# A change to a kernel

A Trainium2 kernel in raw Bass for eight cores. Each change is traced through the code before it is run; then its result is given, and at the end why.

## The inputs

From the reference program:

~~~python
kernel_name = 'mk_seq_postln_d1_jaxref_1024_d3841e'
def setup_inputs(seed: int = 0):
    np.random.seed(seed)
    _w = jnp.asarray
    def _L0_attn_setup():
        import jax, jax.numpy as jnp
        import numpy as np
        import math
        B, T, C = (2, 2048, 1024)
        H = 16
        D = C // H
        def alibi_slopes(n_heads):
            start = 2.0 ** (-2.0 ** (-(math.log2(n_heads) - 3)))
            return jnp.asarray([start * start ** i for i in range(n_heads)], dtype=jnp.float32)
        key = jax.random.key(seed)
        ks = jax.random.split(key, 6)
        x = jax.random.normal(ks[0], (B, T, C), dtype=jnp.float32)
        W_attn = jax.random.normal(ks[1], (C, 3 * C), dtype=jnp.float32) * 0.02
        b_attn = jnp.zeros((3 * C,), dtype=jnp.float32)
        W_proj = jax.random.normal(ks[2], (C, C), dtype=jnp.float32) * 0.02
        b_proj = jnp.zeros((C,), dtype=jnp.float32)
        temperature = jnp.ones((1,), dtype=jnp.float32) * 2.0
        return {'x': x, 'W_attn': W_attn, 'b_attn': b_attn, 'W_proj': W_proj, 'b_proj': b_proj, 'temperature': temperature}
    _L0_attn_in = _L0_attn_setup()
    def _L0_ffn_setup():
        import jax, jax.numpy as jnp
        import numpy as np
        D_IN, D_HID = (1024, 4096)
        def _ternary(key, shape):
            return jax.random.randint(key, shape, -1, 2).astype(jnp.float32)
        def _tlin(x, w, s):
            return jnp.einsum('bsi,oi->bso', x, w) * s
        key = jax.random.key(seed)
        ks = jax.random.split(key, 12)
        inv = lambda fan: 1.0 / np.sqrt(fan).astype(np.float32)
        return {'x': jax.random.normal(ks[0], (4, 2048, D_IN), dtype=jnp.float32), 'w1_w': _ternary(ks[1], (D_HID, D_IN)), 'w1_s': jax.random.uniform(ks[2], (D_HID,), dtype=jnp.float32) * inv(D_IN), 'w2_w': _ternary(ks[3], (D_HID, D_IN)), 'w2_s': jax.random.uniform(ks[4], (D_HID,), dtype=jnp.float32) * inv(D_IN), 'h1_w': _ternary(ks[5], (D_HID, D_HID)), 'h1_s': jax.random.uniform(ks[6], (D_HID,), dtype=jnp.float32) * inv(D_HID), 'h2_w': _ternary(ks[7], (D_HID, D_HID)), 'h2_s': jax.random.uniform(ks[8], (D_HID,), dtype=jnp.float32) * inv(D_HID), 'w3_w': _ternary(ks[9], (D_IN, D_HID)), 'w3_s': jax.random.uniform(ks[10], (D_IN,), dtype=jnp.float32) * inv(D_HID)}
    _L0_ffn_in = _L0_ffn_setup()
    _d = {
        "L0_attn_x": _L0_attn_in["x"],
        "L0_attn_W_attn": _L0_attn_in["W_attn"],
        "L0_attn_b_attn": _L0_attn_in["b_attn"],
        "L0_attn_W_proj": _L0_attn_in["W_proj"],
        "L0_attn_b_proj": _L0_attn_in["b_proj"],
        "L0_attn_temperature": _L0_attn_in["temperature"],
        "L0_ffn_w1_w": _L0_ffn_in["w1_w"],
        "L0_ffn_w1_s": _L0_ffn_in["w1_s"],
        "L0_ffn_w2_w": _L0_ffn_in["w2_w"],
        "L0_ffn_w2_s": _L0_ffn_in["w2_s"],
        "L0_ffn_h1_w": _L0_ffn_in["h1_w"],
        "L0_ffn_h1_s": _L0_ffn_in["h1_s"],
        "L0_ffn_h2_w": _L0_ffn_in["h2_w"],
        "L0_ffn_h2_s": _L0_ffn_in["h2_s"],
        "L0_ffn_w3_w": _L0_ffn_in["w3_w"],
        "L0_ffn_w3_s": _L0_ffn_in["w3_s"],
    }
    _x0 = _d["L0_attn_x"]
    _d["L0_attn_x"] = jax.random.normal(jax.random.fold_in(jax.random.key(seed), 1), (4, 4096, 1024), dtype=_x0.dtype)
    del _x0
    return _d
~~~

## The kernel

This version passes the check below. Parts that the changes do not touch are left out, as marked.

~~~python
import math
import contextlib
import numpy as np
import ml_dtypes
import concourse.bass as bass
# ... lines 6 to 11 stand in the diff
ACT = mybir.ActivationFunctionType
bf16 = ml_dtypes.bfloat16
B, T, C, H, D, HID = 4, 4096, 1024, 16, 64, 4096
NT = 2048
# ... lines 16 to 22 stand in the diff
KB = 1024
KR = 72
# ... lines 25 to 44 left out
def _score_items():
    items = []
    for J in range(4):
# ... lines 48 to 54 left out
        items += [(J, i == 0, i == len(todo) - 1, p) for i, p in enumerate(todo)]
# ... lines 56 to 59 left out
N2 = len(P2)
P2END = [n for n in range(N2) if P2[n][2]]
# ... lines 62 to 76 stand in the diff
    nc = bass.Bass("TRN2", target_bir_lowering=False)
    def inp(name, shape, dtype=F32):
        return nc.dram_tensor(name, list(shape), dtype, kind="ExternalInput")
    def scratch(name, shape, dtype):
        return nc.dram_tensor(name, list(shape), dtype, kind="Internal")
    xt = inp("xt", [8, 128, 8, 512])
    x_own = inp("x_own", [NT, C])
    wt = inp("wt", [6, 128, 8, 512])
    b_attn = inp("b_attn", [3 * C])
    wpt = inp("wpt", [128, 8, C])
    b_proj = inp("b_proj", [C])
    temp = inp("temperature", [1])
    w12t = inp("w12t", [16, 128, 4, 8, 128])
    h1t = inp("h1t", [32, 128, 32, 128])
    h2t = inp("h2t", [32, 128, 32, 128])
    w3t = inp("w3t", [8, 128, 4, C])
    w3s = inp("w3s", [C])
# ... lines 94 to 97 left out
    krows = inp("krows", [H, 8, T], BF16)
    qrows = inp("qrows", [8, NT], BF16)
# ... lines 100 to 112 stand in the diff
    sbc = at("sbc", [128, 1], F32, 1280)
    tmp_bc = at("tmp_bc", [128, 2], F32, 1312)
# ... lines 115 to 117 left out
    Mcols = at("Mcols", [128, 16, 4], F32, 1440)
    Mbf = at("Mbf", [128, 16], BF16, 1696)
# ... lines 120 to 158 stand in the diff
        return where[:, 1024 * at_:1024 * at_ + 1024]
    S = {nm: ctx.enter_context(nc.semaphore(nm)) for nm in SEM_NAMES}
    def meet(e, n, plain=False):
        (e.nop() if plain else e.drain()).then_inc(S["bar"], 1)
        e.wait_ge(S["bar"], 5 * n)
    def tensor_program(e):
        for n, (kind, j) in enumerate(BLOCKS):
            for r in range(8):
# ... lines 167 to 171 left out
                for c in range(8):
# ... lines 173 to 177 left out
                    if kind == "V":
                        if c == 0 and j == 0 and r < 2:
                            e.wait_ge(S[f"lw{2 + r}"], DMA)
                        mm = e.matmul(bank(r), x_fm[:, c, 512 * j + 128 * (r // 2):512 * j + 128 * (r // 2) + 128],
# ... lines 182 to 190 left out
        def maxima(h, i):
            Qs, Ks = Qh[h % NSLOT], Kh[h % NSLOT]
            jb = N1 * h + i
            b0 = 4 + 2 * (jb % 2)
# ... lines 195 to 198 left out
            if i < N1 - 1:
                j, _, _, pieces = P1[i]
                for off, kt, n, tr in pieces:
                    mm = e.matmul(psum[0:128, 512 * b0 + off:512 * b0 + off + 128 * n], Qs[0:KR, 128 * j:128 * j + 128],
                                  Ks[0:KR, 128 * kt:128 * (kt + n)], start=True, stop=tr is None)
                    if tr is not None:
                        mm = e.matmul(psum[0:128, 512 * b0 + tr:512 * b0 + tr + 128], id_bf[:], tri_sb[:, 0, :],
                                      start=False, stop=True)
            else:
                e.wait_ge(S["mbf"], h + 1)
                mm = e.transpose(psum_bf[0:16, 1024 * b0:1024 * b0 + 128], Mbf[:], id_bf[:])
            mm.then_inc(S["p1mm"], 1)
        def values(h, i):
            J, first, last, pieces = P2[i]
            idx = N2 * h + i
# ... lines 214 to 221 stand in the diff
        def scores(h, i):
            Qs, Ks = Qh[h % NSLOT], Kh[h % NSLOT]
            J, _, _, pieces = P2[i]
            idx = N2 * h + i
            if i == 0:
                e.wait_ge(S["mdma"], DMA * (h + 1))
            if idx >= 3:
                e.wait_ge(S["ex"], idx - 2)
            for off, kt, q0, nq, tr in pieces:
                mm = e.matmul(bank(idx % 3, off=off, n=nq), Ks[0:KR, 128 * kt:128 * kt + 128],
                              Qs[0:KR, 512 * J + q0:512 * J + q0 + nq], start=True, stop=not tr)
                if tr:
# ... lines 234 to 239 stand in the diff
            for i in range(N2):
                scores(h, i)
# ... lines 242 to 298 stand in the diff
                for o in range(32):
                    n = 80 * p + 16 + 32 * li + o
                    q = 32 * (2 * p + li) + o
                    e.wait_ge(S[f"wr{n % NRING}"], DMA * (n // NRING + 1))
                    for ts_ in range(2):
# ... lines 304 to 313 stand in the diff
                            elif o == 0:
                                e.wait_ge(S["gel"], 2 * (64 * p + c) + ts_ + 1)
                            src = (a_buf[:, c, 512 * ts_:512 * ts_ + 512] if li == 0
                                   else b_buf[:, ts_, c, :])
                            mm = e.matmul(bank(k % 8), wring[n % NRING][:, c, :], src,
                                          start=(c == 0), stop=(c == 31))
                        mm.then_inc(S["hmm"], 1)
            for c in range(32):
# ... lines 322 to 324 left out
                for q in range(4):
                    for nh in range(2):
                        if c == 0:
                            e.wait_ge(S["gel"], 128 * (p + 1) - 7 + 2 * q + nh)
                        mm = e.matmul(bank(2 * q + nh), a_buf[:, c, 128 * q:128 * q + 128],
                                      w3_rows(p, c)[:, 512 * nh:512 * nh + 512],
                                      start=(c == 0), stop=(c == 31))
                    if c == 31:
                        mm.then_inc(S["w3mm"], 1)
            for q in range(4):
                e.wait_ge(S["za2"], 2 * (8 * p + q) + 2)
                for nh in range(2):
                    for c in range(32):
                        mm = e.matmul(bank(2 * q + nh), a_buf[:, c, 512 + 128 * q:512 + 128 * q + 128],
                                      w3_rows(p, c)[:, 512 * nh:512 * nh + 512],
# ... lines 340 to 345 stand in the diff
        e.reciprocal(sbc[:], tmp_bc[:, 1:2]).then_inc(S["sbcr"], 1)
        e.wait_ge(S["sbcr"], 2)
        e.tensor_scalar_mul(bq_s[:], bq_f[:], sbc[:, 0:1]).then_inc(S["sbcr"], 1)
        e.memset(V_sb[:, :, :, 64:65], 1.0).then_inc(S["one"], 1)
# ... lines 350 to 359 left out
        def row_max(h, i):
            jb = N1 * h + i
            b0 = 4 + 2 * (jb % 2)
# ... lines 363 to 376 left out
            else:
                if h >= 1:
                    e.wait_ge(S["mdma"], DMA * h)
                e.tensor_copy(Mst[:], psum_bf[0:16, 1024 * b0:1024 * b0 + 128]).then_inc(S["p1mx"], 1)
        def recip(n):
            e.wait_ge(S[f"rs{n % 2}"], DMA * (n // 2 + 1))
# ... lines 383 to 448 stand in the diff
                tt = 8 * p + q8
                z = x2r[tt % 3]
                e.wait_ge(S[f"sx{tt % 3}"], DMA * (tt // 3 + 1))
                e.wait_ge(S["w3mm"], tt + 1)
                for nh in range(2):
                    sl_ = slice(512 * nh, 512 * nh + 512)
                    e.scalar_tensor_tensor(silu_t[:, nh, :], bank(2 * (q8 % 4) + nh), 1.0, w3s_bc[:, sl_],
                                           ALU.mult, ALU.mult).then_inc(S["za2"], 1)
                for nh in range(2):
                    sl_ = slice(512 * nh, 512 * nh + 512)
                    e.wait_ge(S["za2"], 2 * tt + nh + 1)
                    e.tensor_tensor(z[:, sl_], z[:, sl_], silu_t[:, nh, :], ALU.add).then_inc(S["sc3"], 1)
                for nh in range(2):
                    sl_ = slice(512 * nh, 512 * nh + 512)
# ... lines 463 to 483 stand in the diff
        for i, n in enumerate(KQ):
            if i >= 2:
                e.wait_ge(S[f"stK{i % 2}"], DMA * (i // 2))
            for r in range(8):
                e.wait_ge(S["a_mm"], 8 * n + r + 1)
                if BLOCKS[n][0] == "K":
                    e.activation(kst[i % 2][:, r, :], bank(r), ACT.Identity,
                                 bias=bk_sb[:, r:r + 1], scale=1.0).then_inc(S["a_kq"], 1)
                else:
                    e.activation(kst[i % 2][:, r, :], bank(r), ACT.Identity,
# ... lines 494 to 504 stand in the diff
                width = sum(p[3] for p in P2[i][3])
                e.wait_ge(S["p2mm"], idx + 1)
                if idx >= NPT:
                    e.wait_ge(S["pv"], idx - NPT + 1)
                e.activation(PT[idx % NPT][:, 0:width], bank(idx % 3, n=width), ACT.Exp).then_inc(S["ex"], 1)
                if i == 1 and h >= 1:
                    y_out(4 * h - 1)
# ... lines 512 to 547 stand in the diff
                    for ts_ in range(2):
                        k = 2 * q + ts_
                        e.wait_ge(S["hmm"], k + 1)
# ... lines 551 to 560 stand in the diff
        def load_w(m, c0=0, c1=8):
            e.dma_start(out=Wa[:, m, c0:c1, :], in_=wt[m, :, c0:c1, :]).then_inc(S[f"lw{m}"], DMA)
# ... lines 563 to 578 left out
        def load_head(h):
            s = h % NSLOT
            if h >= NSLOT:
                e.wait_ge(S["p2mm"], N2 * (h - NSLOT + 1))
            rows = slice(64 * (h % 2), 64 * (h % 2) + 64)
            e.dma_start(out=Kh[s][0:64, :], in_=K_scr[h // 2, rows, :]).then_inc(S[f"sl{s}"], DMA)
# ... lines 585 to 626 stand in the diff
                                in_=w3t[c4].rearrange("q c m -> q (c m)")).then_inc(S[f"wq{c4}"], DMA)
# ... lines 628 to 631 left out
    def sync_program(e):
# ... lines 633 to 638 left out
        e.dma_start(out=bv_bc[:], in_=b_attn[None, 2 * C:3 * C].broadcast_to([128, C])).then_inc(S["bvl"], DMA)
        for i, n in enumerate(KQ):
# ... lines 641 to 643 left out
            e.dma_start(out=dst.rearrange("o p m -> p o m"), in_=kst[i % 2][:]).then_inc(S[f"stK{i % 2}"], DMA)
# ... lines 645 to 713 stand in the diff
        for tt in range(16):
            e.wait_ge(S["ob"], tt + 1)
            e.dma_start(out=out_h[128 * tt:128 * tt + 128, :], in_=x2r[tt % 3][:]).then_inc(S[f"out{tt % 3}"], DMA)
            if tt + 3 < 16:
                e.wait_ge(S[f"out{tt % 3}"], DMA * (tt // 3 + 1))
                e.dma_start(out=x2r[tt % 3][:], in_=x2_scr[128 * (tt + 3):128 * (tt + 3) + 128, :]).then_inc(S[f"sx{tt % 3}"], DMA)
# ... lines 720 to 748 left out
    for J in range(4):
# ... lines 750 to 761 left out
    both = np.stack([_tiles(w1), _tiles(w2)], axis=1)
# ... lines 763 to 781 left out
        "w12t": _tiles_w12(np.asarray(L0_ffn_w1_w, np.float32), np.asarray(L0_ffn_w2_w, np.float32)),
        "h1t": _tiles(np.asarray(L0_ffn_h1_w, np.float32)),
        "h2t": _tiles(np.asarray(L0_ffn_h2_w, np.float32)),
# ... lines 785 to 796 left out
    rows = [_rank_rows(0), _rank_rows(1)]
    in_maps = []
    for c in range(8):
        b, half = c // 2, c % 2
        xo = np.concatenate([x[b, 256 * g:256 * g + 256, :] for s in (half, 1 - half) for g in SUBS[s]], axis=0)
# ... lines 802 to 809 left out
        b, half = c // 2, c % 2
# ... lines 811 to 815 left out
~~~

## The check

Each version is built for the chip and then run in the instruction-level simulator with its race detector on. The run must end, and the outputs must be finite and agree with the reference within bounds. A version can fail by a data race, a semaphore race, a deadlock, NaN or inf, wrong values, a read of memory that it has not written, or a refusal by the build. The simulator fills memory that was never written with NaN and refuses most reads of bytes that still belong to an earlier tile.

## Change 1, to the kernel above

~~~diff
--- before.py
+++ after.py
@@ -6,6 +6,7 @@
 import concourse.mybir as mybir
 from concourse.bass_utils import run_bass_kernel_spmd
 F32 = mybir.dt.float32
+I32 = mybir.dt.int32
 BF16 = mybir.dt.bfloat16
 AX = mybir.AxisListType
 ALU = mybir.AluOpType
@@ -16,7 +17,7 @@
 SUBS = ([0, 3, 4, 7, 8, 11, 12, 15], [1, 2, 5, 6, 9, 10, 13, 14])
 NEG = -1.0e30
 NEG_ROW = -1.0e9
-NSLOT = 4
+NSLOT = 3
 NRING = 3
 NPT = 4
 DMA = 16
@@ -62,15 +63,15 @@
 def _jobs_at(i):
     done = [n for n in range(N1 - 1) if 3 * n // 2 == i]
     return done + ([N1 - 1] if i == N2 - 8 else [])
+CPOS = [26 + 6 * tt for tt in range(8)]
 SEM_NAMES = [
     "bar", "cst", "bvl", "sbcr", "one",
     "a_mm", "a_kq", "a_vv", "stK0", "stK1",
     "mset", "p1mm", "p1mx", "mbf", "mdma",
-    "p2mm", "ex", "pv", "yev", "rcp", "vw0", "vw1", "rs0", "rs1", "yw0", "yw1", "yw2", "wpl",
-    "yt0", "yt1", "xo0", "xo1", "yn", "xbd", "pj", "za", "st", "ln", "lns", "x2d", "x2b", "tr", "fm",
-    "xs0", "xs1", "xs2",
+    "p2mm", "ex", "pv", "yev", "rcp", "vw0", "vw1", "rs0", "rs1", "rb0", "rb1", "yn", "wpl", "bpl",
+    "zl0", "zl1", "zl2", "xbd", "pj", "za", "st", "ln", "x2d", "x2b", "tr", "fm", "xs0", "xs1", "xs2",
     "w3sl", "g1mm", "g2mm", "sil", "glu", "hmm", "gel", "w3mm", "sc3", "za2", "st2",
-    "lnd", "lnds", "ob", "out0", "out1", "out2", "sx0", "sx1", "sx2",
+    "lnd", "ob", "out0", "out1", "out2", "sx0", "sx1", "sx2",
 ] + [f"lx{j}" for j in range(8)] + [f"lw{n}" for n in range(6)] + [f"sl{i}" for i in range(NSLOT)] \
   + [f"wr{i}" for i in range(NRING)] + [f"wq{c}" for c in range(8)]
 def _build():
@@ -100,13 +101,12 @@
     out_h = nc.dram_tensor("out", [NT, C], F32, kind="ExternalOutput")
     K_scr = scratch("K_scr", [8, 128, T], BF16)
     Q_scr = scratch("Q_scr", [8, 128, NT], BF16)
-    y_scr = scratch("y_scr", [8, 128, NT], F32)
     vec_scr = scratch("vec_scr", [16, NT], F32)
     x2_scr = scratch("x2_scr", [NT, C], F32)
     ctx = contextlib.ExitStack()
     def at(name, shape, dtype, offset):
         return nc.alloc_sbuf_tensor_at(name, list(shape), dtype, offset=BASE + offset)
-    BASE = 16896
+    BASE = 16512
     id_bf = at("id_bf", [128, 128], BF16, 0)
     tri_sb = at("tri_sb", [128, 2, 128], BF16, 256)
     scales = at("scales", [128, 4, 32], F32, 768)
@@ -120,39 +120,36 @@
     Mst = at("Mst", [16, 128], BF16, 1728)
     rs = [at(f"rs{i}", [128, 4], F32, 1984 + 32 * i) for i in range(2)]
     rc = [at(f"rc{i}", [128, 4], F32, 2048 + 32 * i) for i in range(2)]
-    lnst = at("lnst", [128, 2, 12], F32, 2112)
-    lnmv = at("lnmv", [128, 2, 2], F32, 2208)
-    lnw = at("lnw", [128, 6, 2], F32, 2240)
-    lnq = at("lnq", [128, 24], F32, 2304)
-    V_sb = at("V_sb", [128, 32, 16, 65], BF16, 3 * KB)
-    x_fm = at("x_fm", [128, 8, T], BF16, 71 * KB)
-    Wa = at("Wa", [128, 6, 8, 512], BF16, 135 * KB)
-    kst = [at(f"kst{i}", [128, 8, 512], BF16, (183 + 8 * i) * KB) for i in range(2)]
-    bv_bc = at("bv_bc", [128, C], F32, 199 * KB)
-    Kh = [at(f"Kh{i}", [KR, T], BF16, (71 + 12 * i) * KB) for i in range(NSLOT)]
-    Qh = [at(f"Qh{i}", [KR, NT], BF16, (79 + 12 * i) * KB) for i in range(NSLOT)]
-    PT = [at(f"PT{i}", [128, 512], BF16, (119 + i) * KB) for i in range(NPT)]
-    yst = [at(f"yst{i}", [65, 512], F32, (123 + 2 * i) * KB) for i in range(3)]
-    Wp_sb = at("Wp_sb", [128, 8, C], BF16, 163 * KB)
-    bproj = at("bproj", [128, C], F32, 179 * KB)
-    yt = [at(f"yt{i}", [128, 8, 256], F32, (3 + 8 * i) * KB) for i in range(2)]
-    rt = [at(f"rt{i}", [128, 8, 256], F32, (19 + 8 * i) * KB) for i in range(2)]
-    y_n = [at(f"y_n{i}", [128, 8, 256], BF16, (35 + 4 * i) * KB) for i in range(2)]
-    xb = [at(f"xb{i}", [128, 2, C], F32, (43 + 8 * i) * KB) for i in range(2)]
-    zb = [at(f"z{i}", [128, 2, C], F32, (59 + 8 * i) * KB) for i in range(3)]
-    x2bf = [at(f"x2bf{i}", [128, 2, C], BF16, (83 + 4 * i) * KB) for i in range(2)]
-    a_buf = at("a_buf", [128, 32, 1024], BF16, 3 * KB)
-    b_buf = at("b_buf", [128, 2, 32, 512], BF16, 67 * KB)
-    x2f = at("x2f", [128, 2, 8, 1024], BF16, 131 * KB)
-    x2r = [at(f"x2r{i}", [128, C], F32, (163 + 4 * i) * KB) for i in range(3)]
-    silu_t = at("silu_t", [128, 2, 512], F32, 175 * KB)
-    w3s_bc = at("w3s_bc", [128, C], F32, 179 * KB)
-    wring = [at(f"wring{i}", [128, 32, 128], BF16, (183 + 8 * i) * KB) for i in range(NRING)]
+    lnc = at("lnc", [128, 24], F32, 2112)
+    lnq = at("lnq", [128, 24], F32, 2208)
+    V_sb = at("V_sb", [128, 32, 16, 65], BF16, 2560)
+    x_fm = at("x_fm", [128, 8, T], BF16, 69120)
+    Wa = at("Wa", [128, 6, 8, 512], BF16, 69120 + 64 * KB)
+    kst = [at(f"kst{i}", [128, 8, 512], BF16, 69120 + (112 + 8 * i) * KB) for i in range(2)]
+    bv_bc = at("bv_bc", [128, C], F32, 69120 + 128 * KB)
+    y_n = at("y_n", [128, 8, NT], BF16, 69120)
+    Kh = [at(f"Kh{i}", [KR, T], BF16, 69120 + (32 + 12 * i) * KB) for i in range(NSLOT)]
+    Qh = [at(f"Qh{i}", [KR, NT], BF16, 69120 + (40 + 12 * i) * KB) for i in range(NSLOT)]
+    zb = [at(f"z{i}", [128, C], F32, 69120 + (44 + 4 * i) * KB) for i in range(3)]
+    x2bf = [at(f"x2bf{i}", [128, C], BF16, 69120 + (56 + 2 * i) * KB) for i in range(2)]
+    bproj = at("bproj", [128, C], F32, 69120 + 60 * KB)
+    PT = [at(f"PT{i}", [128, 512], BF16, 69120 + (80 + i) * KB) for i in range(NPT)]
+    yst = [at(f"yst{i}", [128, 512], F32, 69120 + (84 + 2 * i) * KB) for i in range(3)]
+    rb = [at(f"rb{i}", [128, 512], F32, 69120 + (90 + 2 * i) * KB) for i in range(2)]
+    Wp_sb = at("Wp_sb", [128, 8, C], BF16, 69120 + 96 * KB)
+    a_buf = at("a_buf", [128, 32, 1024], BF16, 2560)
+    b_buf = at("b_buf", [128, 2, 32, 512], BF16, 69120)
+    x2f = [at(f"x2f{p}", [128, 8, 1024], BF16, 69120 + (64 + 16 * p) * KB) for p in range(2)]
+    x2r = [at(f"x2r{i}", [128, C], F32, 69120 + (96 + 4 * i) * KB) for i in range(3)]
+    w3s_bc = at("w3s_bc", [128, C], F32, 69120 + 108 * KB)
+    silu_t = at("silu_t", [128, 2, 512], F32, 69120 + 112 * KB)
+    wring = [at(f"wring{i}", [128, 32, 128], BF16, 69120 + (116 + 8 * i) * KB) for i in range(NRING)]
+    V_flat = V_sb.rearrange("p k h c -> p k (h c)")
     psum = ctx.enter_context(nc.psum_tensor("ps", [128, 4096], F32))
     psum_bf = psum.bitcast(BF16)
     def bank(i, p0=0, p1=128, off=0, n=512):
         return psum[p0:p1, 512 * i + off:512 * i + off + n]
-    w3_early = [x2f[:, p].rearrange("q c m -> q (c m)") for p in range(2)]
+    w3_early = [x2f[p].rearrange("q c m -> q (c m)") for p in range(2)]
     w3_late = b_buf.rearrange("q s c m -> q (s c m)")
     def w3_rows(p, c):
         where, at_ = (w3_early[p], c) if c < 8 else (w3_late, c - 8)
@@ -214,8 +211,9 @@
             e.wait_ge(S["ex"], idx + 1)
             if first and 4 * h + J >= 1:
                 e.wait_ge(S["yev"], 4 * h + J)
+            cols, rows = (slice(65 * h - 64, 65 * h + 64), 128) if h % 2 else (slice(65 * h, 65 * h + 65), 65)
             for n, (off, kt, q0, nq, _) in enumerate(pieces):
-                mm = e.matmul(bank(3, p1=65, off=q0, n=nq), V_sb[:, kt, h, :],
+                mm = e.matmul(bank(3, p1=rows, off=q0, n=nq), V_flat[:, kt, cols],
                               PT[idx % NPT][:, off:off + nq],
                               start=first and n == 0, stop=last and n == len(pieces) - 1)
             mm.then_inc(S["pv"], 1)
@@ -234,6 +232,25 @@
                     mm = e.matmul(bank(idx % 3, off=off, n=128), id_bf[:], tri_sb[:, 1, :],
                                   start=False, stop=True)
             mm.then_inc(S["p2mm"], 1)
+        def project(tt):
+            e.wait_ge(S["yn"], 4 * (H - 1) + tt // 4 + 1)
+            if tt == 0:
+                e.wait_ge(S["wpl"], DMA)
+            for nh in range(2):
+                if tt >= 1:
+                    e.wait_ge(S["za"], 2 * (tt - 1) + nh + 1)
+                for c in range(8):
+                    mm = e.matmul(bank(5 + nh), y_n[:, c, 128 * tt:128 * tt + 128],
+                                  Wp_sb[:, c, 512 * nh:512 * nh + 512], start=(c == 0), stop=(c == 7))
+                mm.then_inc(S["pj"], 1)
+        def transposes(tt):
+            e.wait_ge(S["x2b"], tt + 1)
+            if tt >= 1:
+                e.wait_ge(S["fm"], tt)
+            for c in range(8):
+                mm = e.transpose(psum_bf[0:128, 1024 * 7 + 128 * c:1024 * 7 + 128 * c + 128],
+                                 x2bf[tt % 2][:, 128 * c:128 * c + 128], id_bf[:])
+            mm.then_inc(S["tr"], 1)
         for i in range(N1):
             maxima(0, i)
         for h in range(H):
@@ -242,57 +259,53 @@
                 if h + 1 < H:
                     for n in _jobs_at(i):
                         maxima(h + 1, n)
+                elif i in CPOS:
+                    tt = CPOS.index(i)
+                    project(tt)
+                    if tt >= 2:
+                        transposes(tt - 2)
                 if i >= 2:
                     values(h, i - 2)
                 elif h >= 1:
                     values(h - 1, N2 - 2 + i)
         values(H - 1, N2 - 2)
         values(H - 1, N2 - 1)
-        meet(e, 2)
-        e.wait_ge(S["wpl"], 2 * DMA)
-        for g in range(10):
-            if g < 8:
-                e.wait_ge(S["yn"], g + 1)
-                for tt in (2 * g, 2 * g + 1):
-                    for nh in range(2):
-                        if tt >= 3:
-                            e.wait_ge(S["za"], 2 * (tt - 3) + nh + 1)
-                        for c in range(8):
-                            mm = e.matmul(bank(2 * (tt % 3) + nh), y_n[g % 2][:, c, 128 * (tt % 2):128 * (tt % 2) + 128],
-                                          Wp_sb[:, c, 512 * nh:512 * nh + 512], start=(c == 0), stop=(c == 7))
-                        mm.then_inc(S["pj"], 1)
-            if g >= 2:
-                for u in (2 * g - 4, 2 * g - 3):
-                    e.wait_ge(S["x2b"], u + 1)
-                    if u >= 2:
-                        e.wait_ge(S["fm"], u - 1)
-                    for c in range(8):
-                        mm = e.transpose(psum_bf[0:128, 1024 * (6 + u % 2) + 128 * c:1024 * (6 + u % 2) + 128 * c + 128],
-                                         x2bf[u // 2 % 2][:, u % 2, 128 * c:128 * c + 128], id_bf[:])
-                    mm.then_inc(S["tr"], 1)
-        meet(e, 3)
+        def unit_free(p, u):
+            if p == 0 and u >= 5:
+                e.wait_ge(S["glu" if (u - 5) % 2 else "sil"], (u - 5) // 2 + 1)
+            elif p == 0 and u == 3:
+                e.wait_ge(S["yev"], 4 * H)
+            elif p == 1 and u >= 8:
+                e.wait_ge(S["glu" if u % 2 else "sil"], 64 + (u - 8) // 2 + 1)
+            elif p == 1:
+                e.wait_ge(S["za2"], 2 * (4 + u // 2) + 2)
         for p in range(2):
+            nb = 8 if p else 5
             for o in range(32):
                 n = 80 * p + o // 2
                 if o % 2 == 0:
                     e.wait_ge(S[f"wr{n % NRING}"], DMA * (n // NRING + 1))
                 for ts_ in range(2):
-                    k = 2 * (32 * p + o) + ts_
-                    b0 = 2 * (k % 4)
-                    if k % 64 >= 4:
-                        e.wait_ge(S["sil"], k - 3)
-                    elif p == 1:
-                        e.wait_ge(S["za2"], 2 * (4 + k % 64) + 2)
+                    k = 2 * o + ts_
+                    if p == 0 and k % 3 == 0 and k < 24:
+                        project(8 + k // 3)
+                    if p == 0 and k == 1:
+                        transposes(6)
+                        transposes(7)
+                    if p == 0 and k % 3 == 2 and 5 <= k < 27:
+                        transposes(7 + k // 3)
+                    if o == 0:
+                        e.wait_ge(S["fm"], 8 * p + 4 * ts_ + 4)
+                    unit_free(p, 2 * k)
                     for c in range(8):
-                        mm = e.matmul(bank(b0), wring[n % NRING][:, 16 * (o % 2) + c, :],
-                                      x2f[:, p, c, 512 * ts_:512 * ts_ + 512],
+                        mm = e.matmul(bank(2 * k % nb), wring[n % NRING][:, 16 * (o % 2) + c, :],
+                                      x2f[p][:, c, 512 * ts_:512 * ts_ + 512],
                                       start=(c == 0), stop=(c == 7))
                     mm.then_inc(S["g1mm"], 1)
-                    if k % 64 >= 4:
-                        e.wait_ge(S["glu"], k - 3)
+                    unit_free(p, 2 * k + 1)
                     for c in range(8):
-                        mm = e.matmul(bank(b0 + 1), wring[n % NRING][:, 16 * (o % 2) + 8 + c, :],
-                                      x2f[:, p, c, 512 * ts_:512 * ts_ + 512],
+                        mm = e.matmul(bank((2 * k + 1) % nb), wring[n % NRING][:, 16 * (o % 2) + 8 + c, :],
+                                      x2f[p][:, c, 512 * ts_:512 * ts_ + 512],
                                       start=(c == 0), stop=(c == 7))
                     mm.then_inc(S["g2mm"], 1)
             for li in range(2):
@@ -304,10 +317,13 @@
                         k = 2 * q + ts_
                         if k % 128 >= 8:
                             e.wait_ge(S["gel"], k - 7)
-                        elif k % 2 == 0:
-                            e.wait_ge(S["sil"], 64 * (p + 1) - 3 + (k % 128) // 2)
+                        elif p == 0 and k == 7:
+                            e.wait_ge(S["fm"], 16)
+                        elif p == 0 and k >= 5:
+                            e.wait_ge(S["za"], 32)
                         else:
-                            e.wait_ge(S["glu"], 64 * (p + 1) - 3 + (k % 128) // 2)
+                            u = 127 - (2 - k) % 5 if p == 0 else 120 + k % 128
+                            e.wait_ge(S["glu" if u % 2 else "sil"], 64 * p + u // 2 + 1)
                         for c in range(32):
                             if o == 0 and li == 0:
                                 e.wait_ge(S["glu"], 2 * (32 * p + c) + ts_ + 1)
@@ -340,6 +356,24 @@
                                       start=(c == 0), stop=(c == 31))
                 mm.then_inc(S["w3mm"], 1)
     def vector_program(e):
+        lnc_i, lnq_i = lnc.bitcast(I32), lnq.bitcast(I32)
+        def rstd(ln, ln_i, sem, n0):
+            e.bn_aggr(ln[:, 12:14], ln[:, 0:12]).then_inc(S[sem], 1)
+            e.wait_ge(S[sem], n0 + 1)
+            e.tensor_scalar_add(ln[:, 14:15], ln[:, 13:14], 1e-5).then_inc(S[sem], 1)
+            e.wait_ge(S[sem], n0 + 2)
+            e.tensor_scalar(ln_i[:, 15:16], ln_i[:, 14:15], -0.5, 1597463007.0,
+                            ALU.mult, ALU.add).then_inc(S[sem], 1)
+            for it in range(3):
+                y, n = 15 + it, n0 + 3 + 3 * it
+                e.wait_ge(S[sem], n)
+                e.scalar_tensor_tensor(ln[:, 20:21], ln[:, y:y + 1], ln[:, 14:15], ln[:, y:y + 1],
+                                       ALU.mult, ALU.mult).then_inc(S[sem], 1)
+                e.wait_ge(S[sem], n + 1)
+                e.tensor_scalar(ln[:, 21:22], ln[:, 20:21], -0.5, 1.5, ALU.mult, ALU.add).then_inc(S[sem], 1)
+                e.wait_ge(S[sem], n + 2)
+                e.tensor_tensor(ln[:, y + 1:y + 2], ln[:, y:y + 1], ln[:, 21:22], ALU.mult).then_inc(S[sem], 1)
+            e.wait_ge(S[sem], n0 + 12)
         e.wait_ge(S["cst"], 6 * DMA)
         e.tensor_scalar_mul(tmp_bc[:, 1:2], tmp_bc[:, 0:1], 8.0).then_inc(S["sbcr"], 1)
         e.wait_ge(S["sbcr"], 1)
@@ -383,66 +417,51 @@
             if n >= 2:
                 e.wait_ge(S[f"vw{n % 2}"], DMA * (n // 2))
             e.reciprocal(rc[n % 2][:], rs[n % 2][:]).then_inc(S["rcp"], 1)
+        def c_stats(tt):
+            e.wait_ge(S["xbd"], tt + 1)
+            for nh in range(2):
+                half = zb[tt % 3][:, 512 * nh:512 * nh + 512]
+                e.wait_ge(S["pj"], 2 * tt + nh + 1)
+                e.tensor_tensor(half, bank(5 + nh), half, ALU.add).then_inc(S["za"], 1)
+            for nh in range(2):
+                e.wait_ge(S["za"], 2 * tt + nh + 1)
+                e.bn_stats(lnc[:, 6 * nh:6 * nh + 6], zb[tt % 3][:, 512 * nh:512 * nh + 512]).then_inc(S["st"], 1)
+        def c_rstd(tt):
+            e.wait_ge(S["st"], 2 * tt + 2)
+            rstd(lnc, lnc_i, "ln", 12 * tt)
+        def c_norm(tt):
+            e.tensor_scalar(zb[tt % 3][:], zb[tt % 3][:], lnc[:, 12:13], lnc[:, 18:19],
+                            ALU.subtract, ALU.mult).then_inc(S["x2d"], 1)
         for i in range(N1):
             row_max(0, i)
         for h in range(H):
             for i in range(N2):
-                if i == 9 and h >= 1:
+                if i == 7 and h >= 1:
                     recip(4 * h - 1)
                 for J in range(3):
-                    if i == P2END[J] + 10:
+                    if i == P2END[J] + 8:
                         recip(4 * h + J)
                 if h + 1 < H:
                     for n in _jobs_at(i):
                         row_max(h + 1, n)
+                elif i in CPOS:
+                    c_stats(CPOS.index(i))
+                    c_rstd(CPOS.index(i))
+                    c_norm(CPOS.index(i))
         recip(4 * H - 1)
-        meet(e, 2)
-        for g in range(8):
-            zg = zb[g % 3]
-            e.wait_ge(S["xbd"], g + 1)
-            if g >= 3:
-                e.wait_ge(S[f"xs{g % 3}"], DMA * (g // 3))
-                e.wait_ge(S["x2b"], 2 * (g - 3) + 2)
-            for t in range(2):
-                for nh in range(2):
-                    q = 4 * g + 2 * t + nh
-                    e.wait_ge(S["pj"], q + 1)
-                    e.tensor_tensor(zg[:, t, 512 * nh:512 * nh + 512], bank(2 * ((2 * g + t) % 3) + nh),
-                                    xb[g % 2][:, t, 512 * nh:512 * nh + 512], ALU.add).then_inc(S["za"], 1)
-                for nh in range(2):
-                    q = 4 * g + 2 * t + nh
-                    e.wait_ge(S["za"], q + 1)
-                    e.bn_stats(lnst[:, t, 6 * nh:6 * nh + 6], zg[:, t, 512 * nh:512 * nh + 512]).then_inc(S["st"], 1)
-            for t in range(2):
-                e.wait_ge(S["st"], 4 * g + 2 * t + 2)
-                e.bn_aggr(lnmv[:, t, :], lnst[:, t, :]).then_inc(S["ln"], 1)
-            n0 = 8 * g
-            e.wait_ge(S["ln"], n0 + 2)
-            e.tensor_scalar_add(lnw[:, 0, :], lnmv[:, :, 1], 1e-5).then_inc(S["ln"], 1)
-            e.wait_ge(S["ln"], n0 + 3)
-            e.reciprocal(lnw[:, 1, :], lnw[:, 0, :]).then_inc(S["ln"], 1)
-            e.wait_ge(S["lns"], g + 1)
-            e.tensor_tensor(lnw[:, 3, :], lnw[:, 2, :], lnw[:, 2, :], ALU.mult).then_inc(S["ln"], 1)
-            e.wait_ge(S["ln"], n0 + 5)
-            e.tensor_tensor(lnw[:, 3, :], lnw[:, 3, :], lnw[:, 0, :], ALU.mult).then_inc(S["ln"], 1)
-            e.wait_ge(S["ln"], n0 + 6)
-            e.tensor_scalar(lnw[:, 4, :], lnw[:, 3, :], -0.5, 1.5, ALU.mult, ALU.add).then_inc(S["ln"], 1)
-            e.wait_ge(S["ln"], n0 + 7)
-            e.tensor_tensor(lnw[:, 5, :], lnw[:, 2, :], lnw[:, 4, :], ALU.mult).then_inc(S["ln"], 1)
-            e.wait_ge(S["ln"], n0 + 8)
-            for t in range(2):
-                e.tensor_scalar(zg[:, t, :], zg[:, t, :], lnmv[:, t, 0:1], lnw[:, 5, t:t + 1],
-                                ALU.subtract, ALU.mult).then_inc(S["x2d"], 1)
-        meet(e, 3)
         for p in range(2):
+            nb = 8 if p else 5
             for o in range(32):
                 for ts_ in range(2):
-                    k = 2 * (32 * p + o) + ts_
+                    kk = 2 * o + ts_
+                    k = 64 * p + kk
                     e.wait_ge(S["g2mm"], k + 1)
                     e.wait_ge(S["sil"], k + 1)
-                    e.scalar_tensor_tensor(a_buf[:, o, 512 * ts_:512 * ts_ + 512], bank(2 * (k % 4) + 1),
+                    e.scalar_tensor_tensor(a_buf[:, o, 512 * ts_:512 * ts_ + 512], bank((2 * kk + 1) % nb),
                                            scales[:, 1, o:o + 1], silu_t[:, ts_, :],
                                            ALU.mult, ALU.mult).then_inc(S["glu"], 1)
+                    if k < 24:
+                        (c_stats, c_rstd, c_norm)[k % 3](8 + k // 3)
             if p == 0:
                 e.wait_ge(S["w3sl"], DMA)
             for q8 in range(8):
@@ -463,21 +482,8 @@
                     e.wait_ge(S["sc3"], 2 * tt + nh + 1)
                     e.bn_stats(lnq[:, 6 * nh:6 * nh + 6], z[:, sl_]).then_inc(S["st2"], 1)
                 e.wait_ge(S["st2"], 2 * tt + 2)
-                e.bn_aggr(lnq[:, 12:14], lnq[:, 0:12]).then_inc(S["lnd"], 1)
-                e.wait_ge(S["lnd"], 7 * tt + 1)
-                e.tensor_scalar_add(lnq[:, 14:15], lnq[:, 13:14], 1e-5).then_inc(S["lnd"], 1)
-                e.wait_ge(S["lnd"], 7 * tt + 2)
-                e.reciprocal(lnq[:, 15:16], lnq[:, 14:15]).then_inc(S["lnd"], 1)
-                e.wait_ge(S["lnds"], tt + 1)
-                e.tensor_tensor(lnq[:, 17:18], lnq[:, 16:17], lnq[:, 16:17], ALU.mult).then_inc(S["lnd"], 1)
-                e.wait_ge(S["lnd"], 7 * tt + 4)
-                e.tensor_tensor(lnq[:, 18:19], lnq[:, 17:18], lnq[:, 14:15], ALU.mult).then_inc(S["lnd"], 1)
-                e.wait_ge(S["lnd"], 7 * tt + 5)
-                e.tensor_scalar(lnq[:, 19:20], lnq[:, 18:19], -0.5, 1.5, ALU.mult, ALU.add).then_inc(S["lnd"], 1)
-                e.wait_ge(S["lnd"], 7 * tt + 6)
-                e.tensor_tensor(lnq[:, 20:21], lnq[:, 16:17], lnq[:, 19:20], ALU.mult).then_inc(S["lnd"], 1)
-                e.wait_ge(S["lnd"], 7 * tt + 7)
-                e.tensor_scalar(z[:], z[:], lnq[:, 12:13], lnq[:, 20:21],
+                rstd(lnq, lnq_i, "lnd", 12 * tt)
+                e.tensor_scalar(z[:], z[:], lnq[:, 12:13], lnq[:, 18:19],
                                 ALU.subtract, ALU.mult).then_inc(S["ob"], 1)
     def scalar_program(e):
         e.wait_ge(S["sbcr"], 3)
@@ -494,11 +500,22 @@
                                  bias=bq_s[:, r:r + 1], scale=sbc[:, 0:1]).then_inc(S["a_kq"], 1)
         meet(e, 1)
         def y_out(n):
+            rows = 128 if n // 4 % 2 else 65
             e.wait_ge(S["pv"], N2 * (n // 4) + P2END[n % 4] + 1)
             if n >= 3:
-                e.wait_ge(S[f"yw{n % 3}"], DMA * (n // 3))
-                e.wait_ge(S["rcp"], n - 2)
-            e.copy(yst[n % 3][:], bank(3, p1=65)).then_inc(S["yev"], 1)
+                e.wait_ge(S["yn"], n - 2)
+            e.copy(yst[n % 3][0:rows, :], bank(3, p1=rows)).then_inc(S["yev"], 1)
+        def x2_cast(tt):
+            e.wait_ge(S["x2d"], tt + 1)
+            if tt >= 2:
+                e.wait_ge(S["tr"], tt - 1)
+            e.copy(x2bf[tt % 2][:], zb[tt % 3][:]).then_inc(S["x2b"], 1)
+        def x2_out(tt):
+            e.wait_ge(S["tr"], tt + 1)
+            if tt == 8:
+                e.wait_ge(S["yn"], 4 * H)
+            e.copy(x2f[tt // 8][:, :, 128 * (tt % 8):128 * (tt % 8) + 128],
+                   psum_bf[0:128, 1024 * 7:1024 * 8].rearrange("p (c m) -> p c m", m=128)).then_inc(S["fm"], 1)
         for h in range(H):
             for i in range(N2):
                 idx = N2 * h + i
@@ -512,36 +529,36 @@
                 for J in range(3):
                     if i == P2END[J] + 2:
                         y_out(4 * h + J)
+                if h == H - 1 and i - 10 in CPOS:
+                    x2_cast(CPOS.index(i - 10))
+                if h == H - 1 and i - 14 in CPOS:
+                    x2_out(CPOS.index(i - 14))
         y_out(4 * H - 1)
-        meet(e, 2)
-        for g in range(10):
-            if g < 8:
-                e.wait_ge(S["ln"], 8 * g + 4)
-                e.activation(lnw[:, 2, :], lnw[:, 1, :], ACT.Sqrt).then_inc(S["lns"], 1)
-                for t in range(2):
-                    u = 2 * g + t
-                    e.wait_ge(S["x2d"], u + 1)
-                    if g >= 2:
-                        e.wait_ge(S["tr"], u - 3)
-                    e.copy(x2bf[g % 2][:, t, :], zb[g % 3][:, t, :]).then_inc(S["x2b"], 1)
-            if g >= 2:
-                for u in (2 * g - 4, 2 * g - 3):
-                    e.wait_ge(S["tr"], u + 1)
-                    e.copy(x2f[:, u // 8, :, 128 * (u % 8):128 * (u % 8) + 128],
-                           psum_bf[0:128, 1024 * (6 + u % 2):1024 * (7 + u % 2)]
-                           .rearrange("p (c m) -> p c m", m=128)).then_inc(S["fm"], 1)
-        meet(e, 3)
+        x2_cast(6)
+        x2_cast(7)
         for p in range(2):
+            nb = 8 if p else 5
             for o in range(32):
                 for ts_ in range(2):
-                    k = 2 * (32 * p + o) + ts_
+                    kk = 2 * o + ts_
+                    k = 64 * p + kk
                     e.wait_ge(S["g1mm"], k + 1)
                     if k >= 2:
                         e.wait_ge(S["glu"], k - 1)
                     if o == 0 and p == 1:
                         e.wait_ge(S["sc3"], 16)
-                    e.activation(silu_t[:, ts_, :], bank(2 * (k % 4)), ACT.Silu,
+                    e.activation(silu_t[:, ts_, :], bank(2 * kk % nb), ACT.Silu,
                                  scale=scales[:, 0, o:o + 1]).then_inc(S["sil"], 1)
+                    if k == 0:
+                        x2_out(6)
+                        x2_out(7)
+                    if k % 3 == 0 and 3 <= k < 27:
+                        x2_cast(7 + k // 3)
+                    if k % 3 == 2 and 5 <= k < 27:
+                        x2_out(7 + k // 3)
+            if p == 0:
+                for i in range(3):
+                    e.wait_ge(S[f"xs{i}"], DMA * ((18 - i) // 3))
             for li in range(2):
                 for o in range(32):
                     q = 32 * (2 * p + li) + o
@@ -551,10 +568,6 @@
                         dst = b_buf[:, ts_, o, :] if li == 0 else a_buf[:, o, 512 * ts_:512 * ts_ + 512]
                         e.activation(dst, bank(k % 8), ACT.Gelu,
                                      scale=scales[:, 2 + li, o:o + 1]).then_inc(S["gel"], 1)
-            for q8 in range(8):
-                tt = 8 * p + q8
-                e.wait_ge(S["lnd"], 7 * tt + 3)
-                e.activation(lnq[:, 16:17], lnq[:, 15:16], ACT.Sqrt).then_inc(S["lnds"], 1)
     def gpsimd_program(e):
         def load_x(j, c0=0, c1=8):
             e.dma_start(out=x_fm[:, c0:c1, 512 * j:512 * j + 512], in_=xt[j, :, c0:c1, :]).then_inc(S[f"lx{j}"], DMA)
@@ -585,42 +598,64 @@
             e.dma_start(out=Qh[s][0:64, :], in_=Q_scr[h // 2, rows, :]).then_inc(S[f"sl{s}"], DMA)
             e.dma_start(out=Kh[s][64:KR, :], in_=krows[h]).then_inc(S[f"sl{s}"], DMA)
             e.dma_start(out=Qh[s][64:KR, :], in_=qrows[:]).then_inc(S[f"sl{s}"], DMA)
-        for h in range(NSLOT):
-            load_head(h)
-        e.dma_start(out=Wp_sb[:], in_=wpt[:]).then_inc(S["wpl"], DMA)
-        e.dma_start(out=bproj[:], in_=b_proj[None, :].broadcast_to([128, C])).then_inc(S["wpl"], DMA)
-        for h in range(NSLOT, H):
-            load_head(h)
-        meet(e, 2)
-        e.wait_ge(S["wpl"], 2 * DMA)
-        for g in range(8):
-            e.wait_ge(S[f"yt{g % 2}"], 3 * DMA * (g // 2 + 1))
-            if g >= 2:
-                e.wait_ge(S["pj"], 4 * (g - 2) + 4)
-            e.tensor_tensor(y_n[g % 2][:], yt[g % 2][:], rt[g % 2][:], ALU.mult).then_inc(S["yn"], 1)
-            e.wait_ge(S[f"xo{g % 2}"], DMA * (g // 2 + 1))
-            for t in range(2):
-                ins = e.tensor_tensor(xb[g % 2][:, t, :], xb[g % 2][:, t, :], bproj[:], ALU.add)
-            ins.then_inc(S["xbd"], 1)
+        def norm_y(n):
+            h, J = divmod(n, 4)
+            rows, cols = slice(64 * (h % 2), 64 * (h % 2) + 64), slice(512 * J, 512 * J + 512)
+            e.wait_ge(S[f"rb{n % 2}"], DMA * (n // 2 + 1))
+            if n >= 1:
+                e.wait_ge(S["yn"], n)
+            if n >= 4 * H - 3:
+                e.wait_ge(S["xbd"], 3 * (n - 4 * H + 4))
+            e.tensor_tensor(y_n[rows, h // 2, cols], yst[n % 3][rows, :], rb[n % 2][rows, :], ALU.mult).then_inc(S["yn"], 1)
+        def load_ring(n):
+            p, m = divmod(n, 80)
+            src = w12t[m] if m < 16 else (h1t[m - 16] if m < 48 else h2t[m - 48])
+            if m < 16:
+                src = src.rearrange("q a c m -> q (a c) m")
+            e.dma_start(out=wring[n % NRING][:], in_=src).then_inc(S[f"wr{n % NRING}"], DMA)
         def ring_free(n):
             p, m = divmod(n, 80)
             if m < 16:
                 e.wait_ge(S["g2mm"], 2 * (32 * p + 2 * m + 2))
             else:
                 e.wait_ge(S["hmm"], 2 * (64 * p + m - 15))
+        for h in range(NSLOT):
+            load_head(h)
+        e.dma_start(out=Wp_sb[:], in_=wpt[:]).then_inc(S["wpl"], DMA)
         for n in range(NRING):
-            e.dma_start(out=wring[n][:], in_=w12t[n].rearrange("q a c m -> q (a c) m")).then_inc(S[f"wr{n}"], DMA)
-        meet(e, 3)
+            load_ring(n)
+        for h in range(H - 1):
+            if h >= 1 and h + 2 < H:
+                load_head(h + 2)
+            for n in range(max(4 * h - 1, 0), 4 * h + 3):
+                norm_y(n)
+        def add_bias(tt):
+            e.wait_ge(S[f"zl{tt % 3}"], DMA * (tt // 3 + 1))
+            e.wait_ge(S["yn"], 4 * H - 3 + min(tt // 3, 3))
+            e.tensor_tensor(zb[tt % 3][:], zb[tt % 3][:], bproj[:], ALU.add).then_inc(S["xbd"], 1)
+        e.wait_ge(S["p2mm"], N2 * (H - 1))
+        e.dma_start(out=bproj[:], in_=b_proj[None, :].broadcast_to([128, C])).then_inc(S["bpl"], DMA)
+        norm_y(4 * H - 5)
+        norm_y(4 * H - 4)
+        e.wait_ge(S["bpl"], DMA)
+        for tt in range(3):
+            add_bias(tt)
+        norm_y(4 * H - 3)
+        for tt in range(3, 6):
+            add_bias(tt)
+        norm_y(4 * H - 2)
+        for tt in range(6, 9):
+            add_bias(tt)
+        norm_y(4 * H - 1)
         for p in range(2):
             for m in range(80):
                 n = 80 * p + m
                 if n < NRING:
                     continue
+                if 3 * (n + 6) < 64 and n + 6 < 16:
+                    add_bias(n + 6)
                 ring_free(n - NRING)
-                src = w12t[m] if m < 16 else (h1t[m - 16] if m < 48 else h2t[m - 48])
-                if m < 16:
-                    src = src.rearrange("q a c m -> q (a c) m")
-                e.dma_start(out=wring[n % NRING][:], in_=src).then_inc(S[f"wr{n % NRING}"], DMA)
+                load_ring(n)
                 if m in (40, 44):
                     c4 = (m - 40) // 4
                     e.dma_start(out=w3_early[p][:, 4096 * c4:4096 * c4 + 4096],
@@ -645,69 +680,53 @@
         for i in range(2):
             e.wait_ge(S[f"stK{i}"], DMA * (len(KQ) // 2))
         meet(e, 1, plain=True)
-        def y_store(n):
+        def sums_out(n):
             h, J = divmod(n, 4)
-            cols = slice(512 * J, 512 * J + 512)
+            cols, rows = slice(512 * J, 512 * J + 512), slice(64 * (h % 2), 64 * (h % 2) + 64)
             e.wait_ge(S["yev"], n + 1)
-            e.dma_start(out=y_scr[h // 2, 64 * (h % 2):64 * (h % 2) + 64, cols],
-                        in_=yst[n % 3][0:64, :]).then_inc(S[f"yw{n % 3}"], DMA)
+            e.dma_start(out=rs[n % 2][:], in_=yst[n % 3][63 if h % 2 else 64:64 if h % 2 else 65, :])\
+                .then_inc(S[f"rs{n % 2}"], DMA)
+            e.wait_ge(S["rcp"], n + 1)
+            e.dma_start(out=vec_scr[h, cols].rearrange("(p m) -> p m", m=4), in_=rc[n % 2][:])\
+                .then_inc(S[f"vw{n % 2}"], DMA)
+            e.wait_ge(S[f"vw{n % 2}"], DMA * (n // 2 + 1))
             if n >= 2:
-                e.wait_ge(S["rcp"], n - 1)
-            e.dma_start(out=rs[n % 2][:], in_=yst[n % 3][64:65, :])\
-                .then_inc(S[f"rs{n % 2}"], DMA)
-        def r_store(n):
-            h, J = divmod(n, 4)
-            e.wait_ge(S["rcp"], n + 1)
-            e.dma_start(out=vec_scr[h, 512 * J:512 * J + 512].rearrange("(p m) -> p m", m=4),
-                        in_=rc[n % 2][:]).then_inc(S[f"vw{n % 2}"], DMA)
+                e.wait_ge(S["yn"], n - 1)
+            e.dma_start(out=rb[n % 2][rows, :], in_=vec_scr[h:h + 1, cols].broadcast_to([64, 512]))\
+                .then_inc(S[f"rb{n % 2}"], DMA)
         def m_row(h):
             e.wait_ge(S["p1mx"], N1 * h + N1)
-            e.dma_start(out=Qh[h % NSLOT][64:65, :],
-                        in_=Mst[:]).then_inc(S["mdma"], DMA)
+            e.dma_start(out=Qh[h % NSLOT][64:65, :], in_=Mst[:]).then_inc(S["mdma"], DMA)
+        def load_z(tt):
+            e.dma_start(out=zb[tt % 3][:], in_=x_own[128 * tt:128 * tt + 128, :]).then_inc(S[f"zl{tt % 3}"], DMA)
+        def store_z(tt):
+            e.wait_ge(S["x2d"], tt + 1)
+            e.dma_start(out=x2_scr[128 * tt:128 * tt + 128, :], in_=zb[tt % 3][:]).then_inc(S[f"xs{tt % 3}"], DMA)
+            if tt + 3 < 16:
+                e.wait_ge(S[f"xs{tt % 3}"], DMA * (tt // 3 + 1))
+                e.wait_ge(S["x2b"], tt + 1)
+                load_z(tt + 3)
         m_row(0)
-        for h in range(H):
-            if h >= 1:
-                y_store(4 * h - 1)
-                r_store(4 * h - 2)
-            for J in range(3):
-                y_store(4 * h + J)
-                if 4 * h + J >= 1:
-                    r_store(4 * h + J - 1)
-            if h + 1 < H:
-                m_row(h + 1)
-        y_store(4 * H - 1)
-        r_store(4 * H - 2)
-        r_store(4 * H - 1)
-        for i in range(2):
-            e.wait_ge(S[f"vw{i}"], DMA * 2 * H)
+        for h in range(H - 1):
+            for n in range(max(4 * h - 1, 0), 4 * h + 3):
+                sums_out(n)
+            m_row(h + 1)
+        e.wait_ge(S["p2mm"], N2 * (H - 2))
+        for tt in range(3):
+            load_z(tt)
+        for n in range(4 * H - 5, 4 * H - 2):
+            sums_out(n)
+        for tt in range(2):
+            store_z(tt)
+        sums_out(4 * H - 2)
+        for tt in range(2, 6):
+            store_z(tt)
+        sums_out(4 * H - 1)
+        for tt in range(6, 16):
+            store_z(tt)
         for i in range(3):
-            e.wait_ge(S[f"yw{i}"], DMA * ((4 * H + 2 - i) // 3))
-        meet(e, 2, plain=True)
-        def load_y(g):
-            sem = S[f"yt{g % 2}"]
-            cols = slice(256 * g, 256 * g + 256)
-            e.dma_start(out=yt[g % 2][:], in_=y_scr[:, :, cols].rearrange("c p m -> p c m")).then_inc(sem, DMA)
-            for hh in range(2):
-                e.dma_start(out=rt[g % 2][64 * hh:64 * hh + 64],
-                            in_=vec_scr[None, hh:H:2, cols].broadcast_to([64, 8, 256])).then_inc(sem, DMA)
-            e.dma_start(out=xb[g % 2][:], in_=x_own[cols, :].rearrange("(t p) m -> p t m", p=128)).then_inc(S[f"xo{g % 2}"], DMA)
-        for g in range(8):
-            if g >= 2:
-                e.wait_ge(S["yn"], g - 1)
-                e.wait_ge(S["za"], 4 * (g - 2) + 4)
-            load_y(g)
-            if g >= 2:
-                u = g - 2
-                e.wait_ge(S["x2d"], 2 * u + 2)
-                e.dma_start(out=x2_scr[256 * u:256 * u + 256, :].rearrange("(t p) m -> p t m", p=128),
-                            in_=zb[u % 3][:]).then_inc(S[f"xs{u % 3}"], DMA)
-        for u in (6, 7):
-            e.wait_ge(S["x2d"], 2 * u + 2)
-            e.dma_start(out=x2_scr[256 * u:256 * u + 256, :].rearrange("(t p) m -> p t m", p=128),
-                        in_=zb[u % 3][:]).then_inc(S[f"xs{u % 3}"], DMA)
-        for i in range(3):
-            e.wait_ge(S[f"xs{i}"], DMA * ((10 - i) // 3))
-        meet(e, 3, plain=True)
+            e.wait_ge(S[f"xs{i}"], DMA * ((18 - i) // 3))
+        e.wait_ge(S["pj"], 32)
         e.dma_start(out=w3s_bc[:], in_=w3s[None, :].broadcast_to([128, C])).then_inc(S["w3sl"], DMA)
         for tt in range(3):
             e.dma_start(out=x2r[tt][:], in_=x2_scr[128 * tt:128 * tt + 128, :]).then_inc(S[f"sx{tt}"], DMA)
~~~

### Trace

1. The hunks, in order.
- `I32` is added, `NSLOT` goes 4 to 3, `CPOS = [26, 32, ..., 68]`, and semaphores are renamed.
- `y_scr` goes, `BASE` becomes 16512, and SBUF is relaid: `lnc`, `y_n` for all tokens, `rb`, one-tile `zb`, split `x2f`, `V_flat`.
- PE: odd heads use 128 V columns; `project` uses banks 5 and 6, `transposes` bank 7; both are spread over head 15 and early FFN; `unit_free` gives 5 banks for p=0 and 8 for p=1.
- Vector: `rstd` by integer seed and Newton; `c_stats`, `c_rstd`, `c_norm`. Scalar: `y_out`, `x2_cast`, `x2_out`.
- GpSimd: `norm_y`, `add_bias`, early ring loads. Sync: `sums_out`, `load_z`, `store_z`. Meetings 2 and 3 go on all five programs.

2. Space. V_sb takes 2560 + 66560 = 69120, exactly the next offset. The last ring slot ends at 69120 + 140*1024 = 212480; with BASE this is 228992, below 224 KiB = 229376. `lnc` ends at 2208 and `lnq` at 2304. Nothing printed names a tensor below BASE.

3. Overlaps (KiB above 69120). y_n is 0-32, head slots 32-44, 44-56, 56-68. Head 15 sits in slot 0, 14 in slot 2, 13 in slot 1. zb (44-56) needs head 13 finished: `e.wait_ge(S["p2mm"], N2 * (H - 2))` precedes `load_z`. bproj (60-64) and, through it, x2bf (56-60) and x2f0 (64-80) need head 14 finished: GpSimd waits `N2 * (H - 1)`. x2f1 (80-96) covers PT, yst and rb; `if tt == 8: e.wait_ge(S["yn"], 4 * H)` follows the last norm, whose chain includes all pv. x2r and w3s_bc cover Wp_sb after `pj` 32. b_buf covers y_n and zb: Gelu waits hmm, after all projections on PE, and all xs counts (6, 5 and 5 stores).

4. Odd heads. Columns 65h-64 to 65h+63 put the ones column of head h-1 (65h-1) at row 63 and V_h at rows 64-127. `sums_out` reads row 63; `norm_y` uses rows 64-127 in yst, rb and y_n. Even heads keep y in 0-63 and the sum in 64. The stationary width is 128, and the output is one bank. Rows 0-62 of odd heads are finite and unused.

5. Is yst, rs, rc or rb reused early? For n=3, `y_out` waits yn 1, the norm of n=0; that norm waited rb, issued after vw, after rcp, after rs, so the rs DMA had read yst too. rb load n waits yn n-1, the norm of n-2. rc waits vw of n-2. Each chain closes.

6. Head loads. At h=1 GpSimd loads head 3 after p2mm reaches N2, head 0 done. At h=13 it loads head 15 after 13*N2, head 12 done. Norms 55-58 come at h=14, then 59 and 60; none is omitted. Can the norms ahead of a load stall it? They belong to the head before, whose recips come at P2END+8 and i=7, so the load can run.

7. Head 15 ordering. The lines giving P2END are left out, but the `x2_cast` and `x2_out` calls placed in and after the loop imply N2 of 71 or 72; 72 would fit ends near 5, 19, 41 and 71. project(0) at i=26 needs yn 61, norm 60, whose recip comes near i=13. c_stats(3) at 44 needs xbd 4: load_z(3), from store_z(0), needs x2b 1 at scalar i=36. transposes(0) at 38 needs that cast, and fm 1 comes at scalar i=40 before transposes(1) at 44. sums_out(62) comes after store_z(1), which needs x2b 2 at scalar i=42; recip(62), near 49, follows. c_stats(4) at 50 needs load_z(4), already issued; c_stats(7) at 68 needs load_z(7), released by cast 4 at 60. store_z(5) needs cast 5 at 66, then sums_out(63) meets the last recip. No cycle.

8. FFN interleave. PE k=0 does project(8), needing yn 63; norm 62 needs xbd 6, available. k=1 does transposes(6) and (7); x2_out(6) and (7) come after Silu 0, so fm 8 arrives before the k=1 matmul. The narrow places are the biases tied to ring loads. Bias 14 (n=8) follows ring_free(4), g2mm 20, so PE must finish k=19 while Vector is blocked after glu index 18. k=19 has u=38, freed by glu 17, and u=39, freed by sil 18: both exist. Bias 15 (n=9) needs g2mm 24 with Vector held after glu 21. k=23 has u=46 needing glu 21, u=47 needing sil 22, and transposes(14) needing x2b 15 from c_norm(14) at Vector k=20. All are earlier. Ring slots for k up to 23 are loaded at n=5, before these biases.

9. Banks. For p=0, unit u waits the reader of u-5 with matching parity; bank 3 at u=3 waits yev 64. Banks 0-2 are safe since the last values waited ex; bank 4's maxima readers finished before head 15's M row. At h1, k=0..4 gives u=125, 126, 127, 123, 124, whose residues mod 5 are 0..4. k=5 and 6 wait za 32, k=7 waits fm 16. For p=1, u<8 waits za2 of tt 4-7, u>=8 waits u-8. The PSUM page's ban on two engines in one bank is therefore respected.

10. rstd. Increments are 1+1+1+9 = 12; iterations wait n0+3, +6, +9, then n0+12, and outputs are columns 16, 17 and 18, the one used. Each read after write has a wait, which the Trainium skill's Vector page requires. The seed: 1.0 has bits 1065353216; times -0.5 plus 1597463007 gives about 1064786400, roughly 0.966. The Vector page states integer operands are converted to fp32, exact only below 2^24; rounding by about 128 units is a relative error near 1e-5, which three Newton steps remove. Columns 20 and 21 fit in 24. Whether the builder objects to float immediates on an int32 view is not stated by the Trainium skill.

11. zb and x2bf reuse. load_z(tt+3) waits x2d, xs and x2b for tt; `x2_cast` waits tr of tt-2; `x2_out` and `transposes` alternate on fm and tr; project waits za per bank. Each zl count belongs to one load at a time. GpSimd reads only SBUF, and its operands of one instruction share start partitions. The removed meetings' DRAM read of x2_scr is covered by the final xs waits. V_sb's overwrite by glu follows g2mm, later in PE order, and the Trainium skill says matmuls complete in program order.

12. Weighing. No unordered access, missing producer or circular wait emerged. The riskiest new access is x2f1 over PT, yst and rb, closed by `e.wait_ge(S["yn"], 4 * H)`; the tightest wait is bias 15, closed by the glu 21 and sil 22 counts. The remaining doubt is the int32 view and the unseen P2 schedule. The forecast is a pass.

Verdict before the run: it passes the check (chance of passing: 79 in 100).

### Result

The version passed the check. It also gave the right result on a Trainium2 chip.

## Why change 1 passed

A near version failed with a data race:

~~~text
RaceCondition: Serialization hazard (Pool instruction with Q7 core 0 reading SBUF partitions 64-79 then Pool instruction with Q7 core 4 reading SBUF partitions 64-79): the earlier instruction is Pool instruction #150 and engine Pool is only synchronized with Pool instructions through #147 when the current instruction issues; two Q7 cores both reading, or both writing, the same 16 SBUF partitions at the same time can corrupt data and hang the Pool engine (seen on trn2 hardware). Make the Pool engine wait for the earlier instruction's completion before it issues the current one.
Earlier instruction:
[cut]
~~~

From that version to this one:

~~~diff
--- before.py
+++ after.py
@@ -603,4 +603,8 @@
             rows, cols = slice(64 * (h % 2), 64 * (h % 2) + 64), slice(512 * J, 512 * J + 512)
             e.wait_ge(S[f"rb{n % 2}"], DMA * (n // 2 + 1))
+            if n >= 1:
+                e.wait_ge(S["yn"], n)
+            if n >= 4 * H - 3:
+                e.wait_ge(S["xbd"], 3 * (n - 4 * H + 4))
             e.tensor_tensor(y_n[rows, h // 2, cols], yst[n % 3][rows, :], rb[n % 2][rows, :], ALU.mult).then_inc(S["yn"], 1)
         def load_ring(n):
@@ -628,4 +632,5 @@
         def add_bias(tt):
             e.wait_ge(S[f"zl{tt % 3}"], DMA * (tt // 3 + 1))
+            e.wait_ge(S["yn"], 4 * H - 3 + min(tt // 3, 3))
             e.tensor_tensor(zb[tt % 3][:], zb[tt % 3][:], bproj[:], ALU.add).then_inc(S["xbd"], 1)
         e.wait_ge(S["p2mm"], N2 * (H - 1))
~~~

The version holds because Pool instructions with different start partitions are ordered by completion waits. A Pool instruction's cores are counted from its start partition. The odd-head `norm_y` starts at partition 64, so core 0 reads 64-79; `add_bias` spans 128 partitions from 0, so core 4 reads 64-79. Queue order does not separate cores: the GPSIMD page says consecutive Pool instructions are no barrier, and the message adds that two cores reading the same 16 partitions can corrupt data.

The near version lacks the `yn` and `xbd` waits that the two hunks add, and its message reports exactly core 0 then core 4 on 64-79. In program order the first such pair is `norm_y(60)` then `add_bias(0)`; the message does not name the functions.

Here `add_bias` waits `4 * H - 3 + min(tt // 3, 3)`: 61, 62, 63, then 64, each covering the norm just issued. In the other direction `norm_y` of 61, 62 and 63 waits `xbd` 3, 6 and 9, covering every bias before it. The `yn` wait of n in `norm_y` completes earlier norms in order.

The trace in hindsight. The forecast was right, but step 12 named x2f1 over PT, yst and rb as the riskiest access, while the near version failed on the Pool cores, a hazard that no step checked. Step 11 came nearest: "its operands of one instruction share start partitions" is true but concerns one instruction, while the hazard lies between consecutive ones. Step 8 met one of the deciding waits, `xbd` 6 before norm 62, only as a possible deadlock; the `yn` and `xbd` waits of step 7 are those of PE and Vector. Recounted and standing: bytes 228992, bias 14 and 15 counts (20 and 24), units 38, 39, 46, 47, and the 12 increments of `rstd`. Step 7 rested on left-out `P2` lines and guessed ends. The pass settles the int32 immediates as accepted by the build, and that this schedule ends.

To carry over. When a change mixes Pool instructions that start at partition 64 with ones spanning all 128 partitions, map the cores from each start partition and check, in both directions, that a completion wait separates each pair sharing 16 partitions on different cores.
